# A change to a kernel

A Trainium2 kernel in raw Bass. Each change is traced through the code before it is run; then its result is given, and at the end why.

## The inputs

From the reference program:

~~~python
kernel_name = 'mk_seq_postln_d2_jaxref_r8_4fcd9f'
~~~

The reference program's inputs, by name, type and shape:

~~~text
L0_attn_x: float32 [4, 512, 128]
L0_attn_W_qkv: float32 [384, 128]
L0_attn_W_out: float32 [128, 128]
L0_ffn_shared_w1: float32 [512, 128]
L0_ffn_shared_w2: float32 [128, 512]
L0_ffn_experts_w1: float32 [8, 512, 128]
L0_ffn_experts_w2: float32 [8, 128, 512]
L0_ffn_gate_w: float32 [8, 128]
L1_attn_norm_w: float32 [128]
L1_attn_W_in: float32 [128, 512]
L1_attn_conv_w: float32 [256, 1, 4]
L1_attn_W_x: float32 [256, 96]
L1_attn_W_dt: float32 [64, 256]
L1_attn_b_dt: float32 [256]
L1_attn_A_log: float32 [256, 16]
L1_attn_D_param: float32 [256]
L1_attn_W_out: float32 [256, 128]
L1_ffn_w_router: float32 [128, 8]
L1_ffn_w_gate: float32 [8, 128, 512]
L1_ffn_w_up: float32 [8, 128, 512]
L1_ffn_w_down: float32 [8, 512, 128]
L1_ffn_ws_gate: float32 [128, 512]
L1_ffn_ws_up: float32 [128, 512]
L1_ffn_ws_down: float32 [512, 128]
~~~

## The kernel

This version passes the check below. Parts that the changes do not touch are left out, as marked.

~~~python
import numpy as np
import concourse.bass as bass
from concourse import mybir
from contextlib import ExitStack, contextmanager
F32 = mybir.dt.float32
BF16 = mybir.dt.bfloat16
I32 = mybir.dt.int32
U32 = mybir.dt.uint32
ALU = mybir.AluOpType
ACT = mybir.ActivationFunctionType
AXX = mybir.AxisListType.X
ds = bass.ds
P = 128
D = 128
NB = 4
S = 512
QT = S // P
T = NB * S
NT = T // P
NE = 8
HID = 512
HB = HID // P
ROUTED = (2 * T + NE * (P - 1)) // P
PAIRS = 2 * NT
RING = 8
BACK = 4 * T
EI = 256
EH = EI // P
NS = 16
KC = 4
DTR = 64
BC = 2 * NS
LN_EPS = 1e-5
RMS_EPS = 1e-6
SCALE = float(D) ** -0.5
NEVER = -3.0e38
class Steps:
    def __init__(self, eng, sem):
        self.eng, self.sem, self.n, self.marks = eng, sem, 0, 0
    def mark(self, ins):
        ins.then_inc(self.sem, 1)
        self.n = self.n + 1
        self.marks += 1
    def link(self, ins):
        self.mark(ins)
        self.eng.wait_ge(self.sem, self.n)
    @contextmanager
    def loop(self, lo, hi, per):
        base, before = self.n, self.marks
        with self.eng.Fori(0, hi - lo) as i:
            self.n = base + i * per
            yield i + lo
            assert self.marks - before == per, (self.marks - before, per)
        self.n = base + (hi - lo) * per
class Share:
    def __init__(self, sem, base):
        self.sem, self.base = sem, base
    def at(self, n):
        return self.sem, n + self.base
def build(nc, a, out):
    ctx = ExitStack()
    with ctx:
        def sb(name, shape, dt=F32):
            return ctx.enter_context(nc.sbuf_tensor(name, shape, dt))
        def sem(name):
            return ctx.enter_context(nc.semaphore(name))
        xn_rows = nc.dram_tensor("xn_rows", (T, D), F32).ap()
        y_choice = nc.dram_tensor("y_choice", (2 * T, D), F32).ap()
        bc_rows = nc.dram_tensor("bc_rows", (NB * NS, 2 * S), F32).ap()
# ... lines 70 to 72 left out
        before = sb("before", [P, P])
# ... lines 74 to 102 left out
        shift = sb("shift", [P, QT])
        half = sb("half", [P, 2, NT])
        eps = sb("eps", [P, 2, NT])
        logits = sb("logits", [P, NT, NE])
        rank8 = sb("rank8", [P, NE]); rank8i = sb("rank8i", [P, NE], I32)
        slot_row = sb("slot_row", [P, ROUTED]); slot_rowi = sb("slot_rowi", [P, ROUTED], I32)
        eq = sb("eq", [P, NT, NE]); sc = sb("sc", [P, NT, NE]); l2 = sb("l2", [P, NT, NE])
        oh = [sb(f"oh{k}", [P, NT, NE]) for k in range(2)]
        mm = [sb(f"mm{k}", [P, NT]) for k in range(2)]
        ms = [sb(f"ms{k}", [P, NT]) for k in range(2)]
        mask = sb("mask", [P, NE, NT])
        gap = sb("gap", [P, NT]); egap = sb("egap", [P, NT]); den = sb("den", [P, NT]); zsum = sb("zsum", [P, NT])
        gates = [sb(f"gates{k}", [P, NT]) for k in range(2)]
        carry = sb("carry", [P, NE, NT])
        incl = sb("incl", [P, NE, NT])
        cnt_i = sb("cnt_i", [P, NE], I32); cnt = sb("cnt", [P, NE]); ends = sb("ends", [P, NE]); offs = sb("offs", [P, NE])
        pos = sb("pos", [P, NT, NE]); posk = sb("posk", [P, NT, NE]); posf = sb("posf", [P, 2, NT])
        posi = sb("posi", [P, PAIRS], I32); lane_i = sb("lane_i", [P, PAIRS], I32); slot_i = sb("slot_i", [P, PAIRS], I32)
        lane = sb("lane", [P, PAIRS], BF16); slot_of = sb("slot_of", [P, PAIRS], BF16)
        counti = sb("counti", [P, P], I32); count_up = sb("count_up", [P, P], BF16)
        group_i = sb("group_i", [P, PAIRS], I32); group_no = sb("group_no", [P, PAIRS], BF16)
        row_i = sb("row_i", [P, 1], I32); row_no = sb("row_no", [P, 1])
        slot_ef = sb("slot_ef", [P, ROUTED])
        held = sb("held", [P, ROUTED]); vacant = sb("vacant", [P, ROUTED])
        held_i = sb("held_i", [P, ROUTED], U32); source = sb("source", [P, ROUTED], U32)
        dest = sb("dest", [P, ROUTED], U32)
        slot_e = sb("slot_e", [P, ROUTED], I32)
        xin = [rows[:, (QT + k) * D:(QT + k + 1) * D] for k in range(4)] + [normed[:, k, :] for k in range(4)]
        xT = [sb(f"xT{k}", [P, P]) for k in range(2)]
        wide = sb("wide", [P, 8 * HID])
        th, ga, hs, hT = ([wide[:, (2 * j + k) * HID:(2 * j + k + 1) * HID] for k in range(2)] for j in range(4))
        yout = [sb(f"yout{k}", [P, D]) for k in range(4)] + [pre[:, k, :] for k in range(4)]
        work = sb("work", [P, 12 * 1024])
        def area(at, *shape):
            n = int(np.prod(shape))
            v = work[:, at:at + n]
            if len(shape) == 2:
                v = v.rearrange("p (a b) -> p a b", a=shape[0])
            return v
        past = area(11792, ROUTED, NE)
        xb = area(0, QT, D)
        xbT = area(512, S)
# ... lines 145 to 148 left out
        mx = area(6656, QT); nmx = area(6660, QT); rs = area(6664, QT); rinv = area(6668, QT)
        lane_oh = area(2048, 2048).bitcast(BF16).rearrange("p (g r) -> p g r", g=PAIRS)
        slot_oh = area(4096, PAIRS * ROUTED // 2).bitcast(BF16).rearrange("p (g s) -> p g s", g=PAIRS)
        marks = area(4736, PAIRS * ROUTED).bitcast(BF16).rearrange("p (g c s) -> p g c s", g=PAIRS, c=2)
        sT = [area(6720 + 2048 * k, HB, S) for k in range(2)]
        base = [wide[:, 0:T], area(0, T)]
# ... lines 155 to 169 left out
        def halves_in(w, at):
            return w[:, at:at + EH * S].rearrange("p (h t) -> p h t", h=EH)
# ... lines 172 to 176 left out
        ps = ctx.enter_context(nc.psum_tensor("ps", [P, 8, 512], F32))
        def bank(k, n=512):
            return ps[:, k, 0:n]
        dbu = ps[:, 1:3, :]
        du = ps[:, 4:6, :]
        LOOSE = (0, 3)
        def tile_of(ap, t):
            return ap[:, ds(t * D, D)]
        def x_tile(t):
            return x_all[:, ds(t * D, D)]
        def x_seq(b):
            return x_all[:, ds(b * QT * D, QT * D)].rearrange("p (q w) -> p q w", w=D)
        def tiles(ap):
            return ap.rearrange("p (q d) -> p q d", d=D)
        def layers(name, per_layer):
            s = sem(name)
            return [Share(s, l * per_layer) for l in range(2)]
        def fetches(k):
            return (ROUTED - k + RING - 1) // RING
        ld_x = sem("ld_x"); ld_gate = sem("ld_gate"); ld_att = sem("ld_att"); ld_f0 = sem("ld_f0"); ld_f1 = sem("ld_f1"); ld_ss = sem("ld_ss")
        consts = sem("consts"); diag_set = sem("diag_set")
        w_ps = sem("w_ps"); w_set = sem("w_set")
        pool_step = sem("pool_step"); dve_step = sem("dve_step"); act_step = sem("act_step")
        xb_loaded = sem("xb_loaded"); xbT_ps = sem("xbT_ps"); xbT_set = sem("xbT_set")
        qm_ps = sem("qm_ps"); qmT_set = sem("qmT_set"); v_ps = sem("v_ps"); v_set = sem("v_set")
        scores_ps = sem("scores_ps"); nmax_set = sem("nmax_set"); probs_set = sem("probs_set")
        pT_ps = sem("pT_ps"); pT_set = sem("pT_set"); ctx_ps = sem("ctx_ps"); ctx_added = sem("ctx_added")
        stats_set = layers("stats_set", NB); rstd_set = layers("rstd_set", NB)
        normed_set = layers("normed_set", NB); kept = layers("kept", NB)
        xs_stored = layers("xs_stored", 16 * NB)
        nT_ps = layers("nT_ps", NB); nT_set = layers("nT_set", NB)
        logit_ps = layers("logit_ps", NB); logits_set = layers("logits_set", NB)
        mask_set = layers("mask_set", 1); count_ps = layers("count_ps", 1)
        counts_taken = layers("counts_taken", 1)
        gap_set = layers("gap_set", 1); egap_set = layers("egap_set", 1)
        onehot_set = layers("onehot_set", 1); table_ps = layers("table_ps", 1)
        expert_set = layers("expert_set", 1); idx_set = layers("idx_set", 1)
        sh_ps = layers("sh_ps", NB * HB); gate_set = layers("gate_set", 0); sT_set = layers("sT_set", NB * HB)
        sy_ps = layers("sy_ps", NB); base_set = layers("base_set", NB)
        xin_loaded_ = [layers(f"xin_loaded{k}", 16 * fetches(k)) for k in range(RING)]
        xin_loaded = [[r[l] for r in xin_loaded_] for l in range(2)]
        x_ps = layers("x_ps", ROUTED); xT_set = layers("xT_set", ROUTED)
        h_ps = layers("h_ps", ROUTED); th_set = layers("th_set", 0)
        hs_set = layers("hs_set", ROUTED); hT_ps = layers("hT_ps", ROUTED)
        hT_set = layers("hT_set", ROUTED); y_ps = layers("y_ps", ROUTED)
        yout_set = layers("yout_set", ROUTED)
        ys_sent_ = [layers(f"ys_sent{k}", 16 * fetches(k)) for k in range(RING)]
        ys_sent = [[r[l] for r in ys_sent_] for l in range(2)]
        gathered_ = [layers(f"gathered{k}", NB // 2 * 32) for k in range(2)]
        gathered = [[r[l] for r in gathered_] for l in range(2)]
        fix_mid = sem("fix_mid")
        var_set = layers("var_set", 2)
        std_set = layers("std_set", 2); layer_out = layers("layer_out", NB)
        out_stored = sem("out_stored")
        taps_ps = sem("taps_ps"); taps_set = sem("taps_set"); bias_set = sem("bias_set"); pull_set = sem("pull_set"); rms_set = sem("rms_set")
# ... lines 232 to 244 left out
        def slot_steps(step):
            for i in range(-2, ROUTED + 1):
                step(i)
        before_ps, tiles_ps = (ps[:, 0, P + k * NT * NE:P + (k + 1) * NT * NE] for k in range(2))
        GROUPS = (((0, 1), (1, NB)), tuple((b, b + 1) for b in range(NB)))
        def valid(i, n=ROUTED):
            return 0 <= i < n
        def wait_pos(eng, s, value):
            if value <= 0:
                return
            eng.wait_ge(*s.at(value))
        @block.sync
        def _(sp):
            def load_seq(b):
                if not isinstance(b, int):
                    sp.wait_ge(xbT_ps, b)
                sp.dma_start(xb, a["x"][ds(b * S, S), :].rearrange("(q p) d -> p q d", p=P)).then_inc(xb_loaded, 16)
            def load_weights(done, *pairs):
                for dst, name in pairs:
                    sp.dma_start(dst[:], a[name]).then_inc(done, 16)
# ... lines 265 to 275 left out
            def keep_rows(l, b):
                sp.wait_ge(*normed_set[l].at(b + 1))
                sp.dma_start(xn_rows[ds(b * S, S), :].rearrange("(q p) d -> p q d", p=P),
                             x_seq(b) if l else normed[:, :, :]).then_inc(xs_stored[l].sem, 16)
# ... lines 280 to 295 left out
            def spread_rows(b):
# ... lines 297 to 301 left out
                for j in range(NS):
# ... lines 303 to 305 left out
                    if n >= 4:
                        sp.wait_ge(hc_set, n - 3)
                    sp.dma_start(bc_all[j % 4], bc_rows[n:n + 1, :].to_broadcast([P, 2 * S])).then_inc(bc_loaded[j % 4], 16)
            for b in range(NB):
                spread_rows(b)
# ... lines 311 to 317 left out
        def _(pe):
# ... lines 319 to 325 left out
            def project(b):
                pe.wait_ge(xb_loaded, b * 16 + 16)
                for q in range(QT):
                    last = tr(ps[:, 6, q * P:(q + 1) * P], xb[:, q, :], ident[:, :])
                last.then_inc(xbT_ps, 1)
                pe.wait_ge(xbT_set, b + 1)
                mm_(bank(5), wqk[:, :], xbT, start=True, stop=True).then_inc(qm_ps, 1)
                for q in range(QT):
                    last = mm_(ps[:, 6, q * P:(q + 1) * P], xbT[:, q * P:(q + 1) * P], wvo[:, :], start=True, stop=True)
                last.then_inc(v_ps, 1)
            def turn_rows(l, b):
                pe.wait_ge(*normed_set[l].at(b + 1))
                for q in range(QT):
                    last = tr(ps[:, 5, q * P:(q + 1) * P], normed[:, q, :], ident[:, :])
                last.then_inc(nT_ps[l].sem, 1)
            def score_rows(l, b):
                pe.wait_ge(*nT_set[l].at(b + 1))
                for q in range(QT):
                    last = mm_(ps[:, 6, q * NE:(q + 1) * NE], nT_all[:, b * S + q * P:b * S + (q + 1) * P], gate[l][:, :],
                               start=True, stop=True)
                last.then_inc(logit_ps[l].sem, 1)
                pe.wait_ge(*logits_set[l].at(b + 1))
            def router(l, b):
                turn_rows(l, b)
                score_rows(l, b)
# ... lines 351 to 365 left out
            def shared_down(l, b):
                pe.wait_ge(*sT_set[l].at((b + 1) * HB))
                if b >= 2:
                    pe.wait_ge(*base_set[l].at(b - 1))
                for q in range(QT):
                    for j in range(HB):
                        last = mm_(ps[:, 2 + b % 2, q * P:(q + 1) * P], sT[b % 2][:, j, q * P:(q + 1) * P],
                                   (wd if l else w2)[:, NE * HID + j * D:NE * HID + (j + 1) * D], start=(j == 0), stop=(j == HB - 1))
                last.then_inc(sy_ps[l].sem, 1)
# ... lines 375 to 381 left out
                def turn(q):
                    pe.wait_ge(probs_set, b * QT + (q + 1))
                    if q > 0 or not first:
                        pe.wait_ge(pT_set, b * QT + q)
                    for k in range(QT):
                        last = tr(ps[:, 7, k * P:(k + 1) * P], probs[:, q, k * P:(k + 1) * P], ident[:, :])
                    last.then_inc(pT_ps, 1)
                def context(q):
                    pe.wait_ge(pT_set, b * QT + (q + 1))
                    if q == 0 and not first:
                        pe.wait_ge(ctx_added, b)
                    for k in range(QT):
                        last = mm_(ps[:, 4, q * P:(q + 1) * P], pT[q % 2][:, k * P:(k + 1) * P],
                                   tile_of(v_all, b * QT + k), start=(k == 0), stop=(k == QT - 1))
                    last.then_inc(ctx_ps, 1)
# ... lines 397 to 408 left out
            attend(NB - 1, False, True)
            pe.wait_ge(ld_f0, 32)
            shared_up(0, 0, (0, 1, 2))
            turn_rows(0, NB - 1)
            shared_up(0, 0, (3,))
            score_rows(0, NB - 1)
            def moe(l):
                wa, wb, wc = ((w1, None, w2), (wg, wu, wd))[l]
                hbank = (4, 6)
                pe.wait_ge(*((ld_f0, 32), (ld_f1, 48))[l])
                def counts():
                    pe.wait_ge(*mask_set[l].at(1))
                    if l == 0:
                        pe.wait_ge(*sT_set[0].at(HB))
                    flat = mask[:, :, :].rearrange("p e t -> p (e t)")
                    mm_(before_ps, before[:, :], flat, start=True, stop=True)
                    mm_(tiles_ps, ones[:, :], flat, start=True, stop=True).then_inc(count_ps[l].sem, 1)
                def table():
                    pe.wait_ge(*onehot_set[l].at(1))
                    for g in range(PAIRS):
                        last = mm_(ps[:, 1, 0:2 * ROUTED], lane_oh[:, g, :], marks[:, g, :, :].rearrange("p c s -> p (c s)"),
                                   start=(g == 0), stop=(g == PAIRS - 1))
                    last.then_inc(table_ps[l].sem, 1)
                if l == 0:
                    shared_up(l, 1, (0, 1, 2))
                else:
                    shared_up(l, 0, (3,))
                counts()
                shared_up(l, 1, (3,) if l == 0 else range(HB))
                shared_down(l, 0)
                if l == 0:
                    shared_up(l, 2)
                    shared_down(l, 1)
                    table()
                    shared_up(l, 3)
                else:
                    shared_up(l, 2, (0, 1))
                    table()
                    shared_down(l, 1)
# ... lines 448 to 455 left out
                def expert_of(i):
                    if i not in expert:
                        expert[i] = pe.value_load(slot_e[0:1, i:i + 1], min_val=0, max_val=NE * HID)
                    return expert[i]
                def step(i):
# ... lines 461 to 466 left out
                    if valid(h):
# ... lines 468 to 471 left out
                        last = mm_(bank(hbank[0] + p), xT[p][:, :], wa[:, ds(e, HID)], start=True, stop=True)
                        if wb is not None:
                            last = mm_(bank(hbank[1] + p), xT[p][:, :], wb[:, ds(e, HID)], start=True, stop=True)
                        last.then_inc(h_ps[l].sem, 1)
# ... lines 476 to 494 left out
            pe.wait_ge(diag_set, 2 + EH)
            pe.wait_ge(*yout_set[0].at(ROUTED))
            for k in range(2):
                mm_(bank(6 + k), ones[:, :], tap_diag[:, k * 512:(k + 1) * 512], start=True, stop=True)
            mm_(ps[0:DTR + 1, LOOSE[1], 0:EI], ones[:, 0:DTR + 1], bias_diag, start=True, stop=True).then_inc(taps_ps, 1)
            pe.wait_ge(*hT_set[0].at(ROUTED))
            shared_down(0, 2)
            pe.wait_ge(bias_set, 1)
            shared_down(0, 3)
            def turn_xn(x):
                pe.wait_ge(xn_set, x + 1)
                if x == 1:
                    pe.wait_ge(delta_set, 1)
                if x >= 2:
                    pe.wait_ge(zs_set, x * EH)
                if x >= 3:
                    pe.wait_ge(*nT_set[1].at(x - 2))
                for q in range(QT):
                    last = tr(ps[:, LOOSE[0], q * P:(q + 1) * P], xn[:, q, :], ident[:, :])
                last.then_inc(xn_ps, 1)
            def convolve(x, h):
                pe.wait_ge(xnT_set, x + 1)
                if x == 0 and h == 0:
                    pe.wait_ge(taps_set, 1)
                    pe.wait_ge(bias_set, 1)
                if x == 0 and h == 1:
                    pe.wait_ge(*base_set[0].at(NB))
                if h == 1 and x >= 2:
                    pe.wait_ge(o_added, x - 1)
                for k in range(KC):
                    last = mm_(bank(LOOSE[h]), w_conv[:, k, h * P:(h + 1) * P], xnT[:, k:k + S], start=(k == 0), stop=(k == KC - 1))
                last.then_inc(conv_ps, 1)
            def project_z(x, h):
                if x > 0:
                    pe.wait_ge(relu_set, x)
                mm_(bank(LOOSE[h] if x > 0 else 6 + h), w_in[:, EI + h * P:EI + (h + 1) * P], xnT[:, KC - 1:KC - 1 + S],
                    start=True, stop=True).then_inc(z_ps, 1)
            def project_low(x):
                pe.wait_ge(xa_set, x * EH + EH)
                for h in range(EH):
                    last = mm_(ps[0:DTR + BC, LOOSE[0], :], w_x[:, h, :], xa[:, h, :], start=(h == 0), stop=(h == EH - 1))
                last.then_inc(low_ps, 1)
            def project_dt(x):
                pe.wait_ge(dts_set, x + 1)
                for h in (1, 0):
                    if h == 0:
                        pe.wait_ge(bc_set, x + 1)
                    last = mm_(bank(LOOSE[h]), w_dt[:, h * P:(h + 1) * P], dts[:, :], start=True, stop=True)
                last.then_inc(dl_ps, 1)
            def project_out(b):
                pe.wait_ge(yg_set, b + 1)
                pe.wait_ge(zs_set, min(b + 2, NB) * EH)
                if b > 0:
                    pe.wait_ge(*logits_set[1].at(b))
                for q in range(QT):
                    for h in range(EH):
                        last = mm_(ps[:, LOOSE[1], q * P:(q + 1) * P], yg[:, h, q * P:(q + 1) * P], w_out[:, h, :],
                                   start=(h == 0), stop=(h == EH - 1))
                last.then_inc(o_ps, 1)
            def turn_normed(b):
                pe.wait_ge(*normed_set[1].at(b + 1))
                pe.wait_ge(zs_set, min(b + 3, NB) * EH)
                if b > 0:
                    pe.wait_ge(*nT_set[1].at(b))
                for q in range(QT):
                    last = tr(ps[:, LOOSE[0], q * P:(q + 1) * P], x_tile(b * QT + q), ident[:, :])
                last.then_inc(nT_ps[1].sem, 1)
            def route_out(b):
                pe.wait_ge(*nT_set[1].at(b + 1))
                pe.wait_ge(o_added, b + 1)
                for q in range(QT):
                    last = mm_(ps[:, LOOSE[1], q * NE:(q + 1) * NE], nT_all[:, b * S + q * P:b * S + (q + 1) * P], gate[1][:, :],
                               start=True, stop=True)
                last.then_inc(logit_ps[1].sem, 1)
            def add_up(n, j):
                pe.wait_ge(hc_set, n + 1)
                for h in range(EH):
                    last = mm_(bank(6 + h), ident[:, :], hc[j % 4][:, h, :], start=False, stop=(j == NS - 1))
                last.then_inc(y_sum, 1)
            def add_skip(b):
                if b > 0:
                    pe.wait_ge(yg_set, b)
                else:
                    pe.wait_ge(zs_set, EH)
                for h in range(EH):
                    mm_(bank(6 + h), d_diag[h][:, :], xa[:, h, :], start=True, stop=False)
# ... lines 581 to 629 left out
        def _(act):
            A = nc.scalar.activation
            steps = Steps(act, act_step)
            def cp(dst, src, **kw):
                return A(dst, src, ACT.Copy, **kw)
            act.wait_ge(w_ps, 1)
            cp(wqk[:, :], bank(5, P)).then_inc(w_set, 1)
            act.wait_ge(w_ps, 2)
            cp(wvo[:, :], bank(6, P)).then_inc(w_set, 1)
            def project(b):
                act.wait_ge(xbT_ps, b + 1)
                cp(xbT, bank(6)).then_inc(xbT_set, 1)
            def values(b):
                act.wait_ge(v_ps, b + 1)
                cp(v_all[:, ds(b * S, S)], bank(6)).then_inc(v_set, 1)
            def router(l, b, k=5):
                act.wait_ge(*nT_ps[l].at(b + 1))
                cp(nT_all[:, b * S:(b + 1) * S], bank(k)).then_inc(nT_set[l].sem, 1)
            def attend(b, first, final):
                def soften(q):
                    act.wait_ge(nmax_set, b * QT + (q + 1))
                    A(probs[:, q, :], bank(q), ACT.Exp, bias=nmx[:, q:q + 1], scale=SCALE,
                      accum_out=rs[:, q:q + 1]).then_inc(probs_set, 1)
                for q in range(QT - 1):
# ... lines 654 to 672 left out
            def shared_silu(l, b, blocks=range(HB)):
                for j in blocks:
                    n = b * HB + j
                    act.wait_ge(*sh_ps[l].at(n + 1))
                    if l == 0:
                        if b >= 2:
                            act.wait_ge(*sy_ps[0].at(b - 1))
                        A(sT[b % 2][:, j, :], bank(4 + j if b else j), ACT.Silu).then_inc(sT_set[0].sem, 1)
                    else:
                        if n >= 2:
                            act.wait_ge(*sT_set[1].at(n - 1))
                        A(th[j % 2], bank(4 + j % 2), ACT.Silu)
                        cp(ga[j % 2], bank(6 + j % 2)).then_inc(gate_set[1].sem, 1)
# ... lines 686 to 689 left out
            def moe(l):
                def exp_gaps():
                    act.wait_ge(*gap_set[l].at(1))
                    A(egap[:, :], gap[:, :], ACT.Exp).then_inc(egap_set[l].sem, 1)
                    if l:
                        act.wait_ge(*gap_set[l].at(2))
                        A(sc[:, :, :], l2[:, :, :], ACT.Exp).then_inc(egap_set[l].sem, 1)
# ... lines 697 to 700 left out
                        act.wait_ge(*h_ps[l].at(h + 1))
                        if l:
                            wait_pos(act, hs_set[l], h - 1)
                            A(th[p], bank(4 + p), ACT.Silu).then_inc(th_set[l].sem, 1)
                        else:
                            wait_pos(act, hT_ps[l], h - 1)
                            A(hs[p], bank(4 + p), ACT.Silu).then_inc(hs_set[l].sem, 1)
                    if valid(t):
                        p = i % 2
                        act.wait_ge(*hT_ps[l].at(t + 1))
                        wait_pos(act, y_ps[l], t - 1)
                        cp(hT[p], bank(2 + p)).then_inc(hT_set[l].sem, 1)
                    if valid(y):
                        q = y % RING
                        act.wait_ge(*y_ps[l].at(y + 1))
                        wait_pos(act, ys_sent[l][q], y // RING * 16)
                        cp(yout[q][:, :], bank(y_bank[l][y % 2], D)).then_inc(yout_set[l].sem, 1)
                shared_silu(l, 1)
                shared_silu(l, 2, (0, 1) if l else range(HB))
                exp_gaps()
                if l:
                    act.wait_ge(*sT_set[1].at(2 * HB + 2))
                else:
                    shared_silu(l, 3)
                slot_steps(step)
            def last_norm(b):
                act.wait_ge(pull_set, b + 2)
                for t in range(b * QT, b * QT + QT):
                    last = A(x_tile(t), tile_of(base[1], t), ACT.Identity, bias=pull[:, t:t + 1], scale=inv2[:, 0, t:t + 1])
                last.then_inc(layer_out[1].sem, 1)
            moe(0)
            act.wait_ge(ld_ss, 16 * 10)
            A(a_neg[:, :], a_log[:, :], ACT.Exp).then_inc(a_set, 1)
            act.wait_ge(taps_ps, 1)
            cp(w_dt[DTR:DTR + 1, :], ps[DTR:DTR + 1, LOOSE[1], 0:EI]).then_inc(bias_set, 1)
            def scale_rows(x):
                if x == 0:
                    act.wait_ge(pull_set, 1)
                    for q in range(QT):
                        last = A(xn[:, q, :], tile_of(base[0], q), ACT.Identity, bias=pull[:, q:q + 1],
                                 scale=inv2[:, 1, q:q + 1])
                else:
                    act.wait_ge(rms_set, 1)
                    act.wait_ge(*layer_out[0].at(x + 1))
                    act.wait_ge(xn_ps, x)
                    for q in range(QT):
                        last = A(xn[:, q, :], x_tile(x * QT + q), ACT.Copy, scale=rms[:, x * QT + q:x * QT + q + 1])
                last.then_inc(xn_set, 1)
            def take_xnT(x):
                act.wait_ge(xn_ps, x + 1)
                A(xnT[:, KC - 1:KC - 1 + S], bank(LOOSE[0]), ACT.Copy, scale=norm_w[:, 0:1]).then_inc(xnT_set, 1)
            def activate(x):
                for h in range(EH):
                    act.wait_ge(conv_ps, x * EH + (h + 1))
                    A(xa[:, h, :], bank(LOOSE[h]), ACT.Silu).then_inc(xa_set, 1)
            def activate_z(x, halves=range(EH)):
                for h in halves:
                    act.wait_ge(z_ps, x * EH + (h + 1))
                    if x >= 2:
                        act.wait_ge(yg_set, x - 1)
                    A(zs[x % 2][:, h, :], bank(LOOSE[h] if x > 0 else 6 + h), ACT.Silu).then_inc(zs_set, 1)
            def take_low(x):
                act.wait_ge(low_ps, x + 1)
                cp(dts[0:DTR, :], ps[0:DTR, LOOSE[0], :]).then_inc(dts_set, 1)
                if x > 0:
                    act.wait_ge(bc_stored, x * 32)
                cp(bc[DTR:DTR + BC, :], ps[DTR:DTR + BC, LOOSE[0], :]).then_inc(bc_set, 1)
            def soft_parts(x):
# ... lines 769 to 773 left out
                act.wait_ge(act_step, steps.n)
                steps.link(A(u2, u1, ACT.Exp, scale=-1.0))
                if x == 0:
                    A(u1, u2, ACT.Identity, bias=1.0).then_inc(soft_one, 1)
                else:
# ... lines 779 to 781 left out
                    steps.link(A(u1, u2, ACT.Identity, bias=1.0))
                    A(u3, u1, ACT.Copy, bias=-1.0).then_inc(soft_one, 1)
            def soft_log(x):
                act.wait_ge(soft_one, x + 1)
                A(u1 if x > 0 else u3, u1, ACT.Ln).then_inc(soft_ln, 1)
            def apply_norm(b):
                act.wait_ge(*rstd_set[1].at(b + 1))
                act.wait_ge(o_added, b + 1)
                for q in range(QT):
                    last = A(x_tile(b * QT + q), pre[:, q, :], ACT.Identity, bias=shift[:, q:q + 1], scale=rstd[:, q:q + 1])
                last.then_inc(normed_set[1].sem, 1)
            def take_du(x):
                act.wait_ge(step_set, x)
                act.wait_ge(dbu_set, x * NS)
                cp(du, u1).then_inc(du_set, 1)
            def decay(n, j):
                if n >= 3:
                    act.wait_ge(st_set, n - 2)
                for h in range(EH):
                    lo = 1 if h else 0
                    last = A(dA[n % 3][:, h, lo:S], delta[n // NS % 2][:, h, lo:S], ACT.Exp, scale=a_neg[:, j + h * NS:j + h * NS + 1])
                last.then_inc(dA_set, 1)
            def states(b):
# ... lines 805 to 847 left out
            moe(1)
            act.wait_ge(*hs_set[1].at(ROUTED))
            shared_silu(1, 2, (2, 3))
            shared_silu(1, 3)
# ... lines 852 to 854 left out
        def _(dve):
            V = nc.vector
            steps = Steps(dve, dve_step)
            link = steps.link
            def take_qm(b):
                dve.wait_ge(qm_ps, b + 1)
                V.tensor_copy(qmT, bank(5)).then_inc(qmT_set, 1)
            def take_logits(l, b, k=6):
                dve.wait_ge(*logit_ps[l].at(b + 1))
                V.tensor_copy(logits[:].rearrange("p t e -> p (t e)")[:, ds(b * QT * NE, QT * NE)],
                              ps[:, k, 0:QT * NE]).then_inc(logits_set[l].sem, 1)
            def norm_stats(done):
                for q in range(QT):
                    steps.mark(V.bn_stats(stats[:, q, :], pre[:, q, :]))
                dve.wait_ge(dve_step, steps.n)
                V.tensor_copy(stats_n[:, :], stats[:, :, 0])
                for q in range(QT - 1):
                    V.bn_aggr(mv[:, q, :], stats[:, q, :])
                done(V.bn_aggr(mv[:, QT - 1, :], stats[:, QT - 1, :]))
            NORM_STEPS = QT
            def norm_apply(l, b):
                dve.wait_ge(*rstd_set[l].at(b + 1))
                for q in range(QT):
                    last = V.tensor_scalar(normed[:, q, :], pre[:, q, :], mv[:, q, 0:1], rstd[:, q:q + 1],
                                           ALU.subtract, ALU.mult)
                last.then_inc(normed_set[l].sem, 1)
            def reuse(l, b):
                dve.wait_ge(*xs_stored[l].at(b * 16 + 16))
                dve.wait_ge(*kept[l].at(b + 1))
            def attend_norm(b, between=lambda: None):
                dve.wait_ge(ctx_ps, b * QT + QT)
                for q in range(QT):
                    last = V.scalar_tensor_tensor(out=pre[:, q, :], in0=ps[:, 4, q * P:(q + 1) * P],
                                                  scalar=rinv[:, q:q + 1], in1=x_tile(b * QT + q),
                                                  op0=ALU.mult, op1=ALU.add)
                last.then_inc(ctx_added, 1)
                dve.wait_ge(ctx_added, b + 1)
                norm_stats(lambda ins: ins.then_inc(stats_set[0].sem, 1))
                between()
                norm_apply(0, b)
            ATT_NORM = NORM_STEPS
            def attend(b, first, final):
                for q in range(QT):
                    dve.wait_ge(scores_ps, b * QT + (q + 1))
                    link(V.reduce_max(mx[:, q:q + 1], bank(q), AXX))
                    V.tensor_scalar(nmx[:, q:q + 1], mx[:, q:q + 1], -SCALE, None, ALU.mult).then_inc(nmax_set, 1)
                if not final:
                    take_qm(b + 1)
# ... lines 903 to 913 left out
            link(V.memset(carry[:, :, 0:1], 0.0))
            link(V.tensor_copy(count_up[:, :], counti[:, :]))
            link(V.tensor_copy(group_no[:, :], group_i[:, :]))
            link(V.tensor_copy(row_no[:, :], row_i[:, :]))
            take_qm(0)
            dve.wait_ge(ld_x, 16)
# ... lines 920 to 923 left out
            def last_but_one():
                take_logits(0, NB - 2)
                reuse(0, NB - 2)
            EARLY = NT - QT
            def top_two(t0, t1, done=link):
                n = t1 - t0
                own = slice(t0, t1)
                def over_e(ap):
                    return ap.unsqueeze(2).to_broadcast([P, n, NE])
                src = logits
                for k in range(2):
                    link(V.reduce_max(mm[k][:, own], src[:, own, :], AXX))
                    link(V.tensor_tensor(eq[:, own, :], src[:, own, :], over_e(mm[k][:, own]), ALU.is_equal))
                    link(V.tensor_tensor(sc[:, own, :], eq[:, own, :], rank8[:, :].unsqueeze(1).to_broadcast([P, n, NE]), ALU.mult))
                    link(V.reduce_max(ms[k][:, own], sc[:, own, :], AXX))
                    link(V.tensor_tensor(oh[k][:, own, :], sc[:, own, :], over_e(ms[k][:, own]), ALU.is_equal))
                    if k == 0:
                        link(V.scalar_tensor_tensor(out=l2[:, own, :].rearrange("p t e -> p (t e)"),
# ... lines 942 to 950 left out
            def moe(l):
                tok_exp = [P, NT, NE]
                def over_e(ap):
                    return ap.unsqueeze(2).to_broadcast(tok_exp)
                def over_t(ap):
                    return ap.unsqueeze(1).to_broadcast(tok_exp)
                def routing():
                    dve.wait_ge(*logits_set[l].at(NB))
# ... lines 959 to 965 left out
                    link(V.tensor_tensor_scan(incl[:, :, :].rearrange(flat), carry[:, :, :].rearrange(flat), tiles_ps,
                                              0.0, ALU.mult, ALU.add))
                    link(V.tensor_scalar(cnt_i[:, :], incl[:, :, NT - 1], float(P - 1), None, ALU.add))
                    link(V.tensor_scalar(cnt_i[:, :], cnt_i[:, :], 7, None, ALU.arith_shift_right))
                    link(V.tensor_scalar(cnt[:, :], cnt_i[:, :], float(P), None, ALU.mult))
                    link(V.tensor_tensor_scan(ends[:, :], ones[:, 0:NE], cnt[:, :], 0.0, ALU.mult, ALU.add))
                    link(V.tensor_tensor(offs[:, :], ends[:, :], cnt[:, :], ALU.subtract))
                    link(V.tensor_tensor(incl[:, :, :].rearrange(flat), incl[:, :, :].rearrange(flat), tiles_ps, ALU.subtract))
                    V.tensor_tensor(pos[:, :, :], incl[:, :, :].rearrange("p e t -> p t e"),
                                    before_ps.rearrange("p (e t) -> p t e", e=NE), ALU.add).then_inc(counts_taken[l].sem, 1)
                    dve.wait_ge(*counts_taken[l].at(1))
                    link(V.tensor_tensor(pos[:, :, :], pos[:, :, :], over_t(offs[:, :]), ALU.add))
                    for k in range(2):
                        link(V.tensor_tensor(posk[:, :, :], pos[:, :, :], oh[k][:, :, :], ALU.mult))
                        link(V.reduce_sum(posf[:, k, :], posk[:, :, :], AXX))
                    link(V.tensor_copy(posi[:, :], posf[:, :, :].rearrange("p k t -> p (k t)")))
                    V.tensor_scalar(lane_i[:, :], posi[:, :], P - 1, None, ALU.bitwise_and)
                    link(V.tensor_scalar(slot_i[:, :], posi[:, :], 7, None, ALU.arith_shift_right))
                    V.tensor_copy(lane[:, :], lane_i[:, :])
                    link(V.tensor_copy(slot_of[:, :], slot_i[:, :]))
                    by_lane, by_slot = [P, PAIRS, P], [P, PAIRS, ROUTED]
                    link(V.tensor_tensor(slot_oh, slot_of[:, :].unsqueeze(2).to_broadcast(by_slot),
                                         count_up[:, 0:ROUTED].unsqueeze(1).to_broadcast(by_slot), ALU.is_equal))
                    V.tensor_tensor(marks[:, :, 0, :], slot_oh, group_no[:, :].unsqueeze(2).to_broadcast(by_slot), ALU.mult)
                    V.tensor_scalar(marks[:, :, 1, :], slot_oh, row_no[:, 0:1], None, ALU.mult)
                    V.tensor_tensor(lane_oh, lane[:, :].unsqueeze(2).to_broadcast(by_lane),
                                    count_up[:, :].unsqueeze(1).to_broadcast(by_lane), ALU.is_equal).then_inc(onehot_set[l].sem, 1)
                    shp = [P, ROUTED, NE]
                    link(V.tensor_tensor(past[:, :, :], slot_row[:, :].unsqueeze(2).to_broadcast(shp),
                                         ends[:, :].unsqueeze(1).to_broadcast(shp), ALU.is_ge))
                    link(V.reduce_sum(slot_ef[:, :], past[:, :, :], AXX))
                    V.tensor_scalar(slot_e[:, :], slot_ef[:, :], float(NE - 1), float(HID),
                                    ALU.min, ALU.mult).then_inc(expert_set[l].sem, 1)
                    dve.wait_ge(*table_ps[l].at(1))
                    V.tensor_copy(vacant[:, :], ps[:, 1, ROUTED:2 * ROUTED])
                    link(V.tensor_scalar(held[:, :], ps[:, 1, 0:ROUTED], float(P), None, ALU.mult))
                    link(V.tensor_tensor(held[:, :], held[:, :], vacant[:, :], ALU.add))
                    link(V.tensor_scalar(held_i[:, :], held[:, :], -1.0, 0.0, ALU.add, ALU.max))
                    link(V.tensor_scalar(source[:, :], held_i[:, :], T - 1, None, ALU.bitwise_and))
                    link(V.tensor_scalar(vacant[:, :], held[:, :], 0.0, float(BACK), ALU.is_equal, ALU.mult))
                    V.scalar_tensor_tensor(out=dest[:, :], in0=held[:, :], scalar=-1.0, in1=vacant[:, :],
                                           op0=ALU.add, op1=ALU.add).then_inc(idx_set[l].sem, 1)
                def gating():
                    dve.wait_ge(*egap_set[l].at(1))
                    if l:
                        dve.wait_ge(*egap_set[l].at(2))
                        link(V.reduce_sum(zsum[:, :], sc[:, :, :], AXX))
                        link(V.tensor_scalar(zsum[:, :], zsum[:, :], 1e-8, 1.0, ALU.mult, ALU.add))
                        link(V.tensor_tensor(den[:, :], zsum[:, :], egap[:, :], ALU.add))
                    else:
                        link(V.tensor_scalar(den[:, :], egap[:, :], 1.0, None, ALU.add))
                    link(V.reciprocal(gates[0][:, :], den[:, :]))
                    link(V.tensor_tensor(gates[1][:, :], gates[0][:, :], egap[:, :], ALU.mult))
                def step(i):
                    x, h = i + 2, i + 1
                    if valid(x):
                        p = i % 2
                        dve.wait_ge(*x_ps[l].at(x + 1))
                        wait_pos(dve, h_ps[l], x - 1)
                        V.tensor_copy(xT[p][:, :], bank(x_bank[l][p], P)).then_inc(xT_set[l].sem, 1)
                    if l and valid(h):
                        p = h % 2
                        dve.wait_ge(*th_set[l].at(h + 1))
                        wait_pos(dve, hT_ps[l], h - 1)
                        V.tensor_tensor(hs[p], th[p], bank(6 + p), ALU.mult).then_inc(hs_set[l].sem, 1)
# ... lines 1031 to 1044 left out
            def add_base(l, b):
                dve.wait_ge(*sy_ps[l].at(b + 1))
                dve.wait_ge(*(normed_set if l else kept)[l].at(b + 1))
                V.tensor_tensor(tiles(base[l][:, b * S:(b + 1) * S]), x_seq(b), tiles(bank(2 + b % 2)),
                                ALU.add).then_inc(base_set[l].sem, 1)
# ... lines 1050 to 1064 left out
            def variances(l, g):
                first, end = GROUPS[l][g]
                dve.wait_ge(dve_step, steps.n)
                v = all_mv[:, first * QT:end * QT, 1]
                V.tensor_scalar(spread[:, 1, first * QT:end * QT], v, 1.0 + RMS_EPS, RMS_EPS * LN_EPS, ALU.mult, ALU.add)
                V.tensor_scalar(spread[:, 0, first * QT:end * QT], v, LN_EPS, None, ALU.add).then_inc(var_set[l].sem, 1)
            def pull_mean(l, g):
                first, end = GROUPS[l][g]
                own = slice(first * QT, end * QT)
                dve.wait_ge(*std_set[l].at(g + 1))
                V.scalar_tensor_tensor(out=pull[:, own], in0=all_mv[:, own, 0], scalar=-1.0, in1=inv2[:, 1 - l, own],
                                       op0=ALU.mult, op1=ALU.mult).then_inc(pull_set, 1)
# ... lines 1077 to 1092 left out
            dve.wait_ge(a_set, 1)
            link(V.tensor_scalar(a_neg[:, :], a_neg[:, :], -1.0, None, ALU.mult))
            dve.wait_ge(taps_ps, 1)
            V.memset(xnT[:, 0:KC - 1], 0.0)
            V.tensor_tensor(w_conv[:, :, :], ps[:, 6:8, :].rearrange("p b (k e) -> p (b k) e", e=EI),
                            w_in[:, 0:EI].unsqueeze(1).to_broadcast([P, KC, EI]), ALU.mult).then_inc(taps_set, 1)
            def hand_over():
                dve.wait_ge(soft_one, 1)
                link(V.scalar_tensor_tensor(out=u2, in0=u1, scalar=-1.0, in1=u2, op0=ALU.add, op1=ALU.subtract))
                dve.wait_ge(soft_ln, 1)
                link(V.tensor_tensor(u2, u3, u2, ALU.subtract))
                V.scalar_tensor_tensor(out=delta[0], in0=ps[:, LOOSE[0]:LOOSE[1] + 1:LOOSE[1] - LOOSE[0], :], scalar=0.0, in1=u2,
                                       op0=ALU.max, op1=ALU.add).then_inc(delta_set, 1)
                dve.wait_ge(delta_set, 1)
                link(V.tensor_tensor(du, delta[0], xa, ALU.mult))
            def gate_sum(b):
                dve.wait_ge(y_sum, b * NS + NS)
                dve.wait_ge(zs_set, b * EH + EH)
                V.tensor_tensor(yg, ps[:, 6:8, :], zs[b % 2], ALU.mult).then_inc(yg_set, 1)
            def add_residual(b):
                dve.wait_ge(o_ps, b + 1)
                if b > 0:
                    dve.wait_ge(*normed_set[1].at(b))
                V.scalar_tensor_tensor(out=pre[:, :, :], in0=x_seq(b), scalar=2.0,
                                       in1=tiles(bank(LOOSE[1])), op0=ALU.mult, op1=ALU.add).then_inc(o_added, 1)
                dve.wait_ge(o_added, b + 1)
                norm_stats(lambda ins: ins.then_inc(stats_set[1].sem, 1))
            def state(n, j, between):
# ... lines 1121 to 1123 left out
                if n >= NS and j == 0:
                    dve.wait_ge(du_set, n // NS)
                V.tensor_tensor(dbu, du, bc_all[j % 4][:, 0:S].unsqueeze(1).to_broadcast([P, EH, S]), ALU.mult)\
                    .then_inc(dbu_set, 1)
                between()
# ... lines 1129 to 1136 left out
            def states(b):
                after, before = b > 0, b < NB - 1
                for j in range(NS):
                    def between():
                        if after and j == 1:
                            gate_sum(b - 1)
                        if after and j == 4:
                            add_residual(b - 1)
                        if after and j == 15:
                            take_logits(1, b - 1, LOOSE[1])
                    state(b * NS + j, j, between)
# ... lines 1148 to 1170 left out
        def _(pool):
            G = nc.gpsimd
# ... lines 1173 to 1188 left out
            G.iota(counti[:, :], pattern=[[1, P]], base=0, channel_multiplier=0).then_inc(consts, 1)
            G.iota(group_i[:, :], pattern=[[1, PAIRS]], base=0, channel_multiplier=0).then_inc(consts, 1)
            G.iota(row_i[:, :], pattern=[[1, 1]], base=1, channel_multiplier=1).then_inc(consts, 1)
            G.iota(slot_rowi[:, :], pattern=[[P, ROUTED]], base=0, channel_multiplier=0).then_inc(consts, 1)
            def diagonals():
                pool.wait_ge(ld_ss, 16 * 10)
                pool.wait_ge(*kept[0].at(NB))
                pool.wait_ge(*nT_set[0].at(NB))
                G.tensor_tensor(tap_diag.rearrange("p (k h e) -> p k h e", k=KC, h=EH),
                                ident[:, :].unsqueeze(1).unsqueeze(1).to_broadcast([P, KC, EH, P]),
                                conv[:, :, :].rearrange("p h k -> p k h").unsqueeze(3).to_broadcast([P, KC, EH, P]),
                                ALU.mult).then_inc(diag_set, 1)
                G.tensor_tensor(bias_diag.rearrange("p (h e) -> p h e", h=EH),
                                ident[:, :].unsqueeze(1).to_broadcast([P, EH, P]),
                                b_dt[:, :].unsqueeze(2).to_broadcast([P, EH, P]), ALU.mult).then_inc(diag_set, 1)
                for h in range(EH):
                    G.tensor_scalar(d_diag[h][:, :], ident[:, :], d_par[:, h:h + 1], None, ALU.mult)\
                        .then_inc(diag_set, 1)
            def inverse_std(l, b):
                pool.wait_ge(*stats_set[l].at(b + 1))
                link(G.tensor_tensor(mv[:, :, 1], mv[:, :, 1], eps[:, 0, 0:QT], ALU.add))
                pw = G.tensor_tensor(rstd[:, :], mv[:, :, 1], half[:, 0, 0:QT], ALU.pow)
                if l == 0:
                    pw.then_inc(rstd_set[l].sem, 1)
                else:
                    link(pw)
                    link(G.tensor_tensor(shift[:, :], mv[:, :, 0], rstd[:, :], ALU.mult))
                    G.tensor_scalar(shift[:, :], shift[:, :], -1.0, None, ALU.mult).then_inc(rstd_set[l].sem, 1)
            def inverse_group(l, g):
                first, end = GROUPS[l][g]
                own = slice(first * QT, end * QT)
                pool.wait_ge(*var_set[l].at(g + 1))
                some = slice(0, 2 - l)
                G.tensor_tensor(inv2[:, some, own], spread[:, some, own], half[:, some, own], ALU.pow).then_inc(std_set[l].sem, 1)
            def shared_mult(b, blocks=range(HB)):
                for j in blocks:
                    pool.wait_ge(*gate_set[1].at(b * HB + j + 1))
                    if b >= 2:
                        pool.wait_ge(*sy_ps[1].at(b - 1))
                    G.tensor_tensor(sT[b % 2][:, j, :], th[j % 2], ga[j % 2], ALU.mult).then_inc(sT_set[1].sem, 1)
            def norm_attention():
                def one(b):
                    inverse_std(0, b)
                    pool.wait_ge(*normed_set[0].at(b + 1))
                    G.tensor_copy(x_seq(b), normed[:, :, :]).then_inc(kept[0].sem, 1)
                one(0)
                with steps.loop(1, NB, 1) as b:
                    one(b)
# ... lines 1237 to 1249 left out
            def states(b):
                size = step_size(b + 1)
                for j in range(NS):
# ... lines 1253 to 1257 left out
                    G.tensor_tensor(hc[j % 4], st[n % 3],
                                    bc_all[j % 4][:, S:2 * S].unsqueeze(1).to_broadcast([P, EH, S]), ALU.mult).then_inc(hc_set, 1)
                    if j == 4 and b > 0:
                        inverse_std(1, b - 1)
                    if j in (8, 10, 11, 12) and b < NB - 1:
                        next(size)
            def state_space():
                for g in range(2):
                    inverse_group(0, g)
                for b in range(NB):
                    states(b)
                inverse_std(1, NB - 1)
            def moe(l):
# ... lines 1271 to 1277 left out
                pool.wait_ge(*xs_stored[l].at(16 * NB))
                for i in range(ROUTED + RING):
                    if i < ROUTED:
                        if i >= RING:
                            pool.wait_ge(*x_ps[l].at(i - RING + 1))
                        G.indirect_dma_start(out=xin[i % RING][:, :], out_offset=None, in_=xn_rows,
                                             in_offset=bass.IndirectOffsetOnAxis(ap=source[:, i:i + 1], axis=0))\
                            .then_inc(xin_loaded[l][i % RING].sem, 16)
# ... lines 1286 to 1299 left out
def kernel(**inputs):
# ... lines 1301 to 1331 left out
    args = {k: nc.dram_tensor(f"in_{k}", v.shape, mybir.dt.from_np(v.dtype), kind="ExternalInput").ap()
            for k, v in put.items()}
    out = nc.dram_tensor("out", (T, D), F32, kind="ExternalOutput").ap()
# ... lines 1335 to 1338 left out
~~~

## The check

Each version is built for the chip and then run in the instruction-level simulator with its race detector on. The run must end, and the outputs must be finite and agree with the reference within bounds. A version can fail by a data race, a semaphore race, a deadlock, NaN or inf, wrong values, a read of memory that it has not written, or a refusal by the build. The simulator fills memory that was never written with NaN and refuses most reads of bytes that still belong to an earlier tile.

## Change 1, to the kernel above

~~~diff
--- before.py
+++ after.py
@@ -24,6 +24,7 @@
 PAIRS = 2 * NT
 RING = 8
 BACK = 4 * T
+GROUP_PARTS = 4
 EI = 256
 EH = EI // P
 NS = 16
@@ -118,7 +119,7 @@
         cnt_i = sb("cnt_i", [P, NE], I32); cnt = sb("cnt", [P, NE]); ends = sb("ends", [P, NE]); offs = sb("offs", [P, NE])
         pos = sb("pos", [P, NT, NE]); posk = sb("posk", [P, NT, NE]); posf = sb("posf", [P, 2, NT])
         posi = sb("posi", [P, PAIRS], I32); lane_i = sb("lane_i", [P, PAIRS], I32); slot_i = sb("slot_i", [P, PAIRS], I32)
-        lane = sb("lane", [P, PAIRS], BF16); slot_of = sb("slot_of", [P, PAIRS], BF16)
+        lane = sb("lane", [P, PAIRS]); slot_of = sb("slot_of", [P, PAIRS], BF16)
         counti = sb("counti", [P, P], I32); count_up = sb("count_up", [P, P], BF16)
         group_i = sb("group_i", [P, PAIRS], I32); group_no = sb("group_no", [P, PAIRS], BF16)
         row_i = sb("row_i", [P, 1], I32); row_no = sb("row_no", [P, 1])
@@ -209,7 +210,7 @@
         mask_set = layers("mask_set", 1); count_ps = layers("count_ps", 1)
         counts_taken = layers("counts_taken", 1)
         gap_set = layers("gap_set", 1); egap_set = layers("egap_set", 1)
-        onehot_set = layers("onehot_set", 1); table_ps = layers("table_ps", 1)
+        slots_set = layers("slots_set", 1); marks_set = layers("marks_set", 1); onehot_set = layers("onehot_set", GROUP_PARTS); table_ps = layers("table_ps", 1)
         expert_set = layers("expert_set", 1); idx_set = layers("idx_set", 1)
         sh_ps = layers("sh_ps", NB * HB); gate_set = layers("gate_set", 0); sT_set = layers("sT_set", NB * HB)
         sy_ps = layers("sy_ps", NB); base_set = layers("base_set", NB)
@@ -424,8 +425,10 @@
                     mm_(before_ps, before[:, :], flat, start=True, stop=True)
                     mm_(tiles_ps, ones[:, :], flat, start=True, stop=True).then_inc(count_ps[l].sem, 1)
                 def table():
-                    pe.wait_ge(*onehot_set[l].at(1))
+                    pe.wait_ge(*marks_set[l].at(1))
                     for g in range(PAIRS):
+                        if g % (PAIRS // GROUP_PARTS) == 0:
+                            pe.wait_ge(*onehot_set[l].at(g // (PAIRS // GROUP_PARTS) + 1))
                         last = mm_(ps[:, 1, 0:2 * ROUTED], lane_oh[:, g, :], marks[:, g, :, :].rearrange("p c s -> p (c s)"),
                                    start=(g == 0), stop=(g == PAIRS - 1))
                     last.then_inc(table_ps[l].sem, 1)
@@ -716,6 +719,8 @@
                         wait_pos(act, ys_sent[l][q], y // RING * 16)
                         cp(yout[q][:, :], bank(y_bank[l][y % 2], D)).then_inc(yout_set[l].sem, 1)
                 shared_silu(l, 1)
+                act.wait_ge(*slots_set[l].at(1))
+                A(marks[:, :, 1, :], slot_oh, ACT.Copy, scale=row_no[:, 0:1]).then_inc(marks_set[l].sem, 1)
                 shared_silu(l, 2, (0, 1) if l else range(HB))
                 exp_gaps()
                 if l:
@@ -983,13 +988,15 @@
                     link(V.tensor_scalar(slot_i[:, :], posi[:, :], 7, None, ALU.arith_shift_right))
                     V.tensor_copy(lane[:, :], lane_i[:, :])
                     link(V.tensor_copy(slot_of[:, :], slot_i[:, :]))
-                    by_lane, by_slot = [P, PAIRS, P], [P, PAIRS, ROUTED]
-                    link(V.tensor_tensor(slot_oh, slot_of[:, :].unsqueeze(2).to_broadcast(by_slot),
-                                         count_up[:, 0:ROUTED].unsqueeze(1).to_broadcast(by_slot), ALU.is_equal))
+                    by_slot = [P, PAIRS, ROUTED]
+                    V.tensor_tensor(slot_oh, slot_of[:, :].unsqueeze(2).to_broadcast(by_slot),
+                                    count_up[:, 0:ROUTED].unsqueeze(1).to_broadcast(by_slot), ALU.is_equal).then_inc(slots_set[l].sem, 1)
+                    dve.wait_ge(*slots_set[l].at(1))
                     V.tensor_tensor(marks[:, :, 0, :], slot_oh, group_no[:, :].unsqueeze(2).to_broadcast(by_slot), ALU.mult)
-                    V.tensor_scalar(marks[:, :, 1, :], slot_oh, row_no[:, 0:1], None, ALU.mult)
-                    V.tensor_tensor(lane_oh, lane[:, :].unsqueeze(2).to_broadcast(by_lane),
-                                    count_up[:, :].unsqueeze(1).to_broadcast(by_lane), ALU.is_equal).then_inc(onehot_set[l].sem, 1)
+                    for g in range(PAIRS):
+                        hot = V.tensor_scalar(lane_oh[:, g, :], count_up[:, :], lane[:, g:g + 1], None, ALU.is_equal)
+                        if (g + 1) % (PAIRS // GROUP_PARTS) == 0:
+                            hot.then_inc(onehot_set[l].sem, 1)
                     shp = [P, ROUTED, NE]
                     link(V.tensor_tensor(past[:, :, :], slot_row[:, :].unsqueeze(2).to_broadcast(shp),
                                          ends[:, :].unsqueeze(1).to_broadcast(shp), ALU.is_ge))
~~~

### Trace

1. Hunks in order.
 - Constant `GROUP_PARTS = 4`.
 - `lane` goes from BF16 to F32, `[P, 32]`.
 - New semaphores `slots_set` and `marks_set`, one per layer; `onehot_set` stride becomes 4 per layer.
 - PE `table()`: waits `marks_set` once, then `onehot_set` every 8 groups; reads `lane_oh`, `marks`, writes bank 1.
 - ACT `moe`: after `shared_silu(l, 1)` waits `slots_set`, reads `slot_oh` and `row_no`, writes `marks[:, :, 1, :]`, increments `marks_set`.
 - DVE `routing`: `slot_oh` increments `slots_set` instead of the step semaphore; the `marks` c=1 write is removed; one `lane_oh` instruction becomes 32, with an increment after every eighth.

2. Sizes. T=2048, NT=16, PAIRS=32, ROUTED=(4096+1016)//128=39. `lane_oh` takes work words 2048 to 4096. `slot_oh` takes 32*39/2=624 words, 4096 to 4720. `marks` takes 1248 words, 4736 to 5984. `past` starts at 11792, `sT[0]` at 6720, and `base[1]` is 0 to 2048. None overlaps. `lane` grows by 64 bytes per partition, so a space sum is not worth forming. Two physical semaphores are added, because `layers` makes one per name; the printed names come to fewer than a hundred against the 256 on the core, of which some are reserved.

3. `onehot_set` counts. PAIRS // GROUP_PARTS = 8. DVE increments after g=7, 15, 23, 31, giving 1, 2, 3, 4. PE waits at g=0 for 1, g=8 for 2, g=16 for 3 and g=24 for 4. In layer 1 the base is 4, so the waits are 5, 6, 7, 8 and the count stands at 4 when layer 1 starts. Four increments per layer match `layers("onehot_set", GROUP_PARTS)`. All come from the one DVE queue, so no other engine's increment can satisfy a wait.

4. Does PE at g=0 see finished `lane_oh` tiles 0 to 7? The increment sits on tile 7 only. The Trainium skill's PSUM page calls the VectorE queue strict FIFO, and its VectorE page says the next op does not start until the pipe empties, while warning that this is no visibility fence for a same-engine read. Here the reader is PE behind a completion increment, and tile 7 comes after tiles 0 to 6. The 32 instructions write disjoint 128-element runs and read only `count_up` and `lane`. PE at g=7 reads exactly what the increment is attached to.

5. Is `lane` ready as a pointer scalar? `V.tensor_copy(lane[:, :], lane_i[:, :])` is followed by `link(V.tensor_copy(slot_of...))`, whose wait covers a later instruction, and then by `slot_oh` with `dve.wait_ge(*slots_set[l].at(1))`. The stale-scalar hazard needs ops with no wait between them, and two completion waits stand between these. `lane_i` precedes `link(... slot_i ...)`, which was waited too. `lane` has F32 values 0 to 127 against bf16 `count_up` 0 to 127; both are exact, and the compare computes in fp32. One F32 `[P, 1]` scalar with an SBUF bf16 stream and bf16 output is a legal VectorE form, and `lane[:, g:g + 1]` stays within 32 columns.

6. `slot_oh` used to be linked; now it increments `slots_set` and DVE waits on that. The `marks` c=0 product therefore still reads completed bytes. `steps.n` is not advanced, and the step semaphore is not incremented either, so later `link` counts stay matched. Is this stretch inside a `steps.loop` with a fixed count? `routing` runs from `moe` with Python loops, and no loop is printed around it. Lines 1031 to 1044 and 1050 to 1064 are left out and are not guessed at.

7. ACT operand check. `A(marks[:, :, 1, :], slot_oh, ACT.Copy, scale=row_no[:, 0:1])` uses Copy with a pointer scale, as `scale_rows` does with `rms`. `row_no` is F32, linked on DVE at the start from `row_i` (base 1, so 1 to 128). ACT reads it after `slots_set`, which follows that link. Output shape `[P, 32, 39]` equals the input shape. Integers to 128 fit bf16 exactly, and 0 or 1 times them is exact. Copy is filler in every table set by the Trainium skill's ScalarE page. The values equal the removed VectorE product.

8. Do ACT and DVE collide in `marks`? Per group, c=0 covers bytes 0 to 77 and c=1 covers 78 to 155; the group pitch is 156. Byte 77 ends one writer's run and byte 78 begins the other's, so no byte is shared. The 2-byte start is aligned to the element, as the skill's SBUF page requires. The whole-word replacement rule belongs to PSUM only. Both engines merely read `slot_oh` at the same time.

9. Does PE wait for both halves of `marks`? c=1: `pe.wait_ge(*marks_set[l].at(1))`. c=0: the DVE write precedes tile 7, which carries `onehot_set` 1. Both waits precede the g=0 matmul. The accumulation group stays in bank 1 with `start` at g=0; pausing it between groups clears nothing, provided no other bank 1 matmul enters, and PE issues only `table`'s matmuls there.

10. Ordering of the moved write against earlier and later owners of words 4096 to 5984. ACT starts after `slots_set`, which DVE raises after every wait that used to guard its own `marks` write. No earlier user is left unordered that was ordered before. Later writers reach the area after `table_ps`, and PE raises `table_ps` only after `marks_set`, which completes ACT's read of `slot_oh` and its write. So DVE's `idx_set` and everything behind it also follow ACT.

11. Cycle test, layer 0. ACT blocks on `slots_set` after sT 5 to 8. DVE needs `count_ps`; PE `counts()` needs `mask_set` and `sT_set` 4, both independent of ACT's new wait. PE then does `shared_up(0, 1, (3,))`, `shared_down(0, 0)`, `shared_up(0, 2)` and `shared_down(0, 1)`, which needs `sT_set` 8: ACT has issued that before blocking. `table()` then needs `marks_set`, which needs only `slots_set`. ACT's third block comes later, and PE's table does not need it.

12. Cycle test, layer 1. ACT before the new wait reaches n=7, which needs `sT_set` 6 from Pool's `shared_mult`. PE's `counts()` comes before `shared_up(1, 1)`, so DVE can reach `slot_oh` without block 1. PE's `shared_up(1, 2, (0, 1))` before `table()` needs ACT to have drained earlier banks at most, which occurs by n=7. Pool's order in `moe` and the waits of `shared_up` are left out; nothing printed puts Pool's first eight products behind `idx_set`.

13. Does DVE wait for ACT's `exp_gaps` before `slot_oh`? `exp_gaps` now sits behind `slots_set`, so an `egap_set` wait ahead of it would be a cycle. The printed body of `routing` from the scan to `idx_set` holds no `egap_set` wait; that wait is in the separate `gating`. Where `gating()` is called is left out, as are lines 959 to 965, so this stays a residual risk and not a finding.

14. Weighing. The riskiest new access is ACT's write of `marks[:, :, 1, :]` beside DVE's c=0 write. It is closed by disjoint bytes, by the `slots_set` wait in front and by the `marks_set` wait in PE. The counts agree in both layers, the operands are legal and the values are unchanged. The remaining doubt is a hidden call order around `gating()`. The forecast is that the version passes.

Verdict before the run: it passes the check (chance of passing: 85 in 100).

### Result

The version passed the check. It also gave the right result on a Trainium2 chip.

## Why change 1 passed

A near version failed with a semaphore race:

~~~text
SemaphoreRace: PE (I-677) waits for semaphore $142 onehot_set >= 2, which can be met by DVE (I-7007) (incremented it to 1), Activation (I-5540) (incremented it to 2) and also by DVE (I-7007) (incremented it to 1), DVE (I-7015) (incremented it to 3): on hardware the wait may pass after either.
~~~

From that version to this one:

~~~diff
--- before.py
+++ after.py
@@ -211,5 +211,5 @@
         counts_taken = layers("counts_taken", 1)
         gap_set = layers("gap_set", 1); egap_set = layers("egap_set", 1)
-        slots_set = layers("slots_set", 1); onehot_set = layers("onehot_set", GROUP_PARTS + 1); table_ps = layers("table_ps", 1)
+        slots_set = layers("slots_set", 1); marks_set = layers("marks_set", 1); onehot_set = layers("onehot_set", GROUP_PARTS); table_ps = layers("table_ps", 1)
         expert_set = layers("expert_set", 1); idx_set = layers("idx_set", 1)
         sh_ps = layers("sh_ps", NB * HB); gate_set = layers("gate_set", 0); sT_set = layers("sT_set", NB * HB)
@@ -426,7 +426,8 @@
                     mm_(tiles_ps, ones[:, :], flat, start=True, stop=True).then_inc(count_ps[l].sem, 1)
                 def table():
+                    pe.wait_ge(*marks_set[l].at(1))
                     for g in range(PAIRS):
                         if g % (PAIRS // GROUP_PARTS) == 0:
-                            pe.wait_ge(*onehot_set[l].at(g // (PAIRS // GROUP_PARTS) + 2))
+                            pe.wait_ge(*onehot_set[l].at(g // (PAIRS // GROUP_PARTS) + 1))
                         last = mm_(ps[:, 1, 0:2 * ROUTED], lane_oh[:, g, :], marks[:, g, :, :].rearrange("p c s -> p (c s)"),
                                    start=(g == 0), stop=(g == PAIRS - 1))
@@ -720,5 +721,5 @@
                 shared_silu(l, 1)
                 act.wait_ge(*slots_set[l].at(1))
-                A(marks[:, :, 1, :], slot_oh, ACT.Copy, scale=row_no[:, 0:1]).then_inc(onehot_set[l].sem, 1)
+                A(marks[:, :, 1, :], slot_oh, ACT.Copy, scale=row_no[:, 0:1]).then_inc(marks_set[l].sem, 1)
                 shared_silu(l, 2, (0, 1) if l else range(HB))
                 exp_gaps()
~~~

The easiest place to break is the first matmul of `table()`. It reads `marks[:, g, :, :]`, whose c=1 half now comes from Activation, and `lane_oh[:, g, :]` from DVE.

The near version counted both engines on `onehot_set` and waited for `g // (PAIRS // GROUP_PARTS) + 2`, so 2 at g=0. It meant one DVE increment plus Activation's. The message shows the wait can be met by I-7007 and Activation's I-5540, or by I-7007 and I-7015, both DVE. I-7007 and I-7015 are eight ids apart, which likely makes them the increments after tiles 7 and 15. By the second route PE could read c=1 of `marks` before Activation wrote it. A partial sum from two unordered engines need not say which of them arrived; the message shows such a case.

Here `A(marks[:, :, 1, :], ...)` increments `marks_set`, and `pe.wait_ge(*marks_set[l].at(1))` stands before the loop. `onehot_set` now has only DVE increments, at g = 7, 15, 23 and 31, against waits for 1 to 4, and 5 to 8 in layer 1. DVE's c=0 product precedes tile 7 on the same queue. Activation starts behind `slots_set`, so it reads a finished `slot_oh`.

The trace in hindsight. The forecast was right. Step 3 decided it: all `onehot_set` increments "come from the one DVE queue". Step 9 completed it by pairing `marks_set` for c=1 with the DVE increment for c=0. The counts hold on recount: waits 1 to 4 and 5 to 8, `marks` at words 4736 to 5984, bytes 0 to 77 and 78 to 155 in a 156-byte group.

Steps 11 to 13 leaned on left-out lines: `shared_up`, Pool's order in `moe`, and the call to `gating()`. The simulator pass settles that no cycle arises there in the run, and the separate chip run gave the right result.

To carry over. When part of a buffer's writing moves to a second engine, check that no wait on a shared count can be met by later increments of the first engine in place of the second's; here a separate semaphore for Activation's write removed that route.
